# A change to a kernel

A Trainium2 kernel in raw Bass. Each change is traced through the code before it is run; then its result is given, and at the end why.

## The inputs

From the reference program:

~~~python
kernel_name = 'mk_adj_preln_d1_adj_r2_9347f2'
_drawn_inputs = setup_inputs
def setup_inputs(seed: int=0):
    np.random.seed(seed)
    _w = jnp.asarray
    def _rec_inputs():
        import jax
        import jax.numpy as jnp
        _gk = jax.random.key(seed)
        x = 7.22e-05 + 1 * jax.random.normal(jax.random.fold_in(_gk, 1), (32, 256, 512), jnp.float32)
        _a = jax.random.bernoulli(jax.random.fold_in(_gk, 2), 0.0078125, (32, 256, 256))
        _a = jnp.logical_or(_a, jnp.swapaxes(_a, -1, -2))
        _a = jnp.logical_or(_a, jnp.eye(256, dtype=bool))
        _af = _a.astype(jnp.float32)
        _af = _af * jax.random.uniform(jax.random.fold_in(_gk, 3), (32, 256, 256), jnp.float32, 0.05, 4.42607)
        adj = _af
        return (x, adj)
    x, adj = _rec_inputs()
    def _L0_gnn_setup():
        import jax, jax.numpy as jnp
        import numpy as np
        NUM_HEADS = 16
        key = jax.random.key(seed)
        ks = jax.random.split(key, 7)
        B, N, D = (16, 256, 512)
        return {'x': jax.random.normal(ks[0], (B, N, D), dtype=jnp.float32), 'spatial_encoding': jax.random.normal(ks[1], (B, N, N), dtype=jnp.float32), 'edge_encoding': jax.random.normal(ks[2], (B, N, N), dtype=jnp.float32), 'Wq': jax.random.normal(ks[3], (D, D), dtype=jnp.float32) * D ** (-0.5), 'Wk': jax.random.normal(ks[4], (D, D), dtype=jnp.float32) * D ** (-0.5), 'Wv': jax.random.normal(ks[5], (D, D), dtype=jnp.float32) * D ** (-0.5), 'Wo': jax.random.normal(ks[6], (D, D), dtype=jnp.float32) * D ** (-0.5)}
    _L0_gnn_all = _L0_gnn_setup()
    _L0_gnn_in = {k: v for k, v in _L0_gnn_all.items() if k in ('Wq', 'Wk', 'Wv', 'Wo')}
    del _L0_gnn_all
    return {'x': x, 'adj': adj, 'L0_gnn_Wq': _L0_gnn_in['Wq'], 'L0_gnn_Wk': _L0_gnn_in['Wk'], 'L0_gnn_Wv': _L0_gnn_in['Wv'], 'L0_gnn_Wo': _L0_gnn_in['Wo']}
def setup_inputs(seed=0):
    import zlib
    import numpy as np
    out = dict(_drawn_inputs(seed))
    spreads = {}
    factors = {'L0_gnn_Wq': 3.433, 'L0_gnn_Wk': 3.386}
    for name, (base, spread) in spreads.items():
        noise = np.random.default_rng([zlib.crc32(name.encode()), seed]).standard_normal(out[name].shape)
        drawn = base * np.exp(spread * noise) if base else spread * noise
        out[name] = jnp.asarray(drawn.astype(out[name].dtype))
    for name, factor in factors.items():
        out[name] = (out[name] * factor).astype(out[name].dtype)
    return out
~~~

## The kernel

This version passes the check below. Parts that the changes do not touch are left out, as marked.

~~~python
# ... lines 1 to 3 stand in the diff
F32 = mybir.dt.float32
F16 = mybir.dt.float16
I32 = mybir.dt.int32
ACT = mybir.ActivationFunctionType
ALU = mybir.AluOpType
AX = mybir.AxisListType
NB, N, D, H = 32, 256, 512, 16
HD = D // H
P = 128
NU = N // P
NC = D // P
HC = P // HD
NK = 3
EPS = 1e-5
H_UP = 10
W_UP = 14
DOWN = 2.0 ** -19
# ... lines 21 to 26 stand in the diff
    def __init__(self, i, off, prev, cur, nxt):
        self.i, self.off = i, off
        self.prev, self.cur, self.nxt = prev, cur, nxt
        self.first = i == 0 and off == -1 if isinstance(i, int) else False
    def batch(self, d):
        return 2 * self.i + (self.off + d)
    def par(self, d):
        return (self.off + d) % 2
    def half(self, d):
        return self.i + (self.off + d) // 2
    def has(self, d):
        return {-1: self.prev, 0: self.cur, 1: self.nxt}[d]
    def uses(self, j):
        return self.prev if j in (4, 5) else self.nxt
def emit(nc, x_d, adj_d, wq_d, wk_d, wv_d, wo_d, out_d):
    xv = x_d.rearrange("b (u p) d -> b p u d", p=P)
    av = adj_d.rearrange("b (u p) m -> b p u m", p=P)
    ov = out_d.rearrange("b (u p) d -> b p u d", p=P)
    ctx = ExitStack()
    with ctx:
        def sb(name, shape, dt=F32):
            return ctx.enter_context(nc.sbuf_tensor(name, shape, dt))
        def sem(name):
            return ctx.enter_context(nc.semaphore(name))
        ident = sb("ident", [P, P])
        head_mask = sb("head_mask", [P, HC])
        w_nat = sb("w_nat", [P, 4, NC, D])
        w_hi = sb("w_hi", [P, 4, NC, D], F16)
        w_lo = sb("w_lo", [P, 4, NC, D], F16)
# ... lines 56 to 66 left out
        xs = sb("xs", [P, 2, NU, D])
        xn = sb("xn", [P, NU, D])
        x_res = sb("x_res", [P, 2, NU, D])
        adj_raw = sb("adj_raw", [P, 2, NU, N])
        adj_s = sb("adj_s", [P, 2, NU, N])
# ... lines 72 to 79 left out
        ht_hi = sb("ht_hi", [P, 2, NC, N], F16)
        ht_lo = sb("ht_lo", [P, 2, NC, N], F16)
        q_hi = sb("q_hi", [P, NC, N], F16)
        q_lo = sb("q_lo", [P, NC, N], F16)
        k_hi = sb("k_hi", [P, NC, N], F16)
        k_lo = sb("k_lo", [P, NC, N], F16)
        k_sum = sb("k_sum", [P, NC])
        k_diag = sb("k_diag", [P, NC, HC], F16)
        q_stack = sb("q_stack", [NK * HD, 2, HC, NC, N], F16)
        k_stack = sb("k_stack", [NK * HD, 2, HC, NC, N], F16)
        v_sb = sb("v_sb", [P, 2, NU, D])
        logits = sb("logits", [P, 4, NU, N])
        probs = sb("probs", [P, 4, NU, N])
# ... lines 93 to 101 stand in the diff
        S_BANK, PT_BANK, PV_BANK, PJ_BANK, AUX_BANK = 0, 2, 4, 5, 7
        W_BANKS, TOP_COL = 4, P
        def max_bank(w):
            return PV_BANK if w < 3 else AUX_BANK
        waits_met = sem("waits_met")
        w_in = [sem(f"w_in{w}") for w in range(4)]
        x_in = [sem(f"x_in{i}") for i in range(2)]
        adj_in = [sem(f"adj_in{i}") for i in range(2)]
        xres_in = [sem(f"xres_in{i}") for i in range(2)]
        out_done = [sem(f"out_done{i}") for i in range(2)]
        q_stacked = sem("q_stacked")
        k_stacked = [sem(f"k_stacked{j}") for j in range(HC)]
# ... lines 114 to 129 left out
        xn_ready = sem("xn_ready")
        adj_scaled = sem("adj_scaled")
        adj_checked = sem("adj_checked")
# ... lines 133 to 135 left out
        pj_full = sem("pj_full")
        pj_hi = sem("pj_hi")
        pj_taken = [sem(f"pj_taken{i}") for i in range(2)]
        k_diag_ready = sem("k_diag_ready")
        scores_ready = sem("scores_ready")
        logits_ready = sem("logits_ready")
        probs_ready = sem("probs_ready")
# ... lines 143 to 151 stand in the diff
            if isinstance(value, int) and value <= 0:
                return
# ... lines 154 to 159 stand in the diff
            return (NJ // 2) * t.batch(1) + (j // 2 + 1)
        def full_step(t, j):
            if t.nxt:
                return 3 if j == 3 and not t.prev else 1
            return {4: 5, 5: 3}[j]
        def taken_step(t, j):
            if t.nxt:
                return 2 if j in (2, 3) and not t.prev else 1
            return 4
        def bank_free_at(t, j):
            return pj_taken_at(t, j) - (1 if t.nxt else 3)
        def aux_at(t, k):
            return 3 * t.batch(1) + (k + 3)
        def head(t, s):
            d = s // H
            return (d, s % H) if t.has(d) else (None, None)
# ... lines 176 to 179 left out
        def residual_steps(t):
            return (6, 8) if t is last else (10, 12)
        WO_STEP = 7
        first = Slot(0, -1, False, False, True)
        second = Slot(0, 0, False, True, True)
# ... lines 185 to 187 left out
        last = Slot(0, NB - 1, True, True, False)
        tail = Slot(0, NB, True, False, False)
        LOOPS = (NB - 2) // 2
        def run(eng, slot):
            slot(first)
            slot(second)
# ... lines 194 to 196 left out
            slot(last)
# ... lines 198 to 200 left out
        def _(sp):
            def load_w(w, w_d):
                sp.dma_start(w_nat[:, w], w_d.rearrange("(o p) k -> p o k", p=P)).then_inc(w_in[w], 16)
            sp.dma_start(xs[:, 0], xv[0]).then_inc(x_in[0], 16)
            load_w(0, wq_d)
            load_w(1, wk_d)
            load_w(2, wv_d)
            sp.dma_start(xs[:, 1], xv[1]).then_inc(x_in[1], 16)
            sp.dma_start(adj_raw[:, 0], av[0]).then_inc(adj_in[0], 16)
            load_w(3, wo_d)
            for i in range(2):
                sp.sem_inc(out_done[i], 16 * NU)
# ... lines 213 to 245 stand in the diff
            def wrap(t, d):
                b = t.batch(d)
                return b % NB
            run(sp, slot)
            for i in range(2):
                sp.wait_ge(out_done[i], 16 * NU * (NB // 2 + 1))
                sp.wait_ge(x_in[i], 16 * (NB // 2 + 1))
                sp.wait_ge(adj_in[i], 16 * (NB // 2 + (i == 0)))
        @block.gpsimd
        def _(pool):
            g = nc.gpsimd
            g.memset(ident[:], 0.0).then_inc(consts_set, 1)
            g.memset(minus_half[:], -0.5).then_inc(consts_set, 1)
            pool.wait_ge(consts_set, 2)
            g.affine_select(out=ident[:], in_=ident[:], compare_op=ALU.not_equal, fill=1.0, base=0,
# ... lines 261 to 263 left out
            def layernorm(t, d):
# ... lines 265 to 269 left out
                settle(pool)
                for u in range(NU):
                    g.tensor_scalar(xn[:, u, :], xs[:, t.par(d), u, :], neg_mean[:, u:u + 1],
                                    rstd[:, u:u + 1], ALU.add, ALU.mult).then_inc(xn_ready, 1)
            layernorm(first, 1)
            def scale_adj(t):
                pool.wait_ge(adj_in[t.par(1)], 16 * t.half(1) + 16)
                need(pool, logits_ready, NU * H * t.batch(0))
# ... lines 278 to 300 stand in the diff
                        pool.wait_ge(pj_hi, 4 * t.batch(1) + 4)
                        g.tensor_tensor(k_diag[:], k_sum[:].unsqueeze(2).broadcast_to([P, NC, HC]),
                                        head_mask[:].unsqueeze(1).broadcast_to([P, NC, HC]), ALU.mult)\
                         .then_inc(k_diag_ready, 1)
            run(pool, slot)
        @block.scalar
        def _(act):
# ... lines 308 to 312 left out
            def take_weight(w, kc, bank):
                act.wait_ge(wt_ready, NC * w + kc + 1)
                a.activation(w_hi[:, w, kc, :], ps[:, bank, :], ACT.Copy, scale=w_scale[:, w:w + 1])\
                 .then_inc(wt_hi_taken, 1)
            def take_h(t, d, k, full):
                act.wait_ge(aux_full, full)
                a.activation(ht_hi[:, t.par(d), 2 * k:2 * k + 2, :],
                             ps[:, AUX_BANK, :].rearrange("p (c n) -> p c n", c=2), ACT.Relu)\
                 .then_inc(aux_hi, 1)
            take_h(first, 1, 0, 1)
            take_weights(0)
            take_h(first, 1, 1, 2)
            take_weights(1)
            def exp_rows(t, s):
# ... lines 327 to 352 stand in the diff
                    need(act, q_stacked, 16 * NK * HC * t.batch(1))
                    if not t.first:
                        act.wait_ge(aux_full, aux_at(t, 2) - 3)
                a.activation(q_hi[:, 2 * g:2 * g + 2, :],
                             ps[:, PJ_BANK + g, :].rearrange("p (c n) -> p c n", c=2), ACT.Copy,
                             scale=-DOWN).then_inc(pj_hi, 1)
            def take_k(t, g):
                act.wait_ge(pj_full, pj_full_at(t, 2 + g))
                if g == 0:
                    need(act, scores_ready, H * t.batch(0) + HC if t.cur else 0)
                for c in range(2):
                    e = a.activation(k_hi[:, 2 * g + c, :], ps[:, PJ_BANK + g, N * c:N * c + N], ACT.Copy,
                                     scale=DOWN, accum_out=k_sum[:, 2 * g + c:2 * g + c + 1])
                e.then_inc(pj_hi, 1)
            def take_v(t, d, u):
                act.wait_ge(pj_full, NJ * t.batch(d) + (7 + u))
                if u == 0:
                    need(act, pv_done, NC * t.batch(d - 1))
                a.activation(v_sb[:, t.par(d), u, :], ps[:, PJ_BANK + u, :], ACT.Copy, scale=DOWN)\
# ... lines 372 to 378 stand in the diff
                        if s in (2, 4):
                            take_q(t, s // 2 - 1)
                        if s in (6, 8):
                            take_k(t, s // 2 - 3)
                        if s in take_h_steps(t):
                            k = take_h_steps(t).index(s)
                            take_h(t, 2, k, aux_at(t, k))
                        if s == 14:
                            take_v(t, 1, 0)
                    if t.first and s == 8:
                        take_weights(2)
                    if t is second and s - 1 in range(WO_STEP, WO_STEP + NC):
# ... lines 391 to 400 stand in the diff
            v = nc.vector
            v.memset(w_up[:], 2.0 ** W_UP).then_inc(consts_dve, 1)
            v.memset(head_mask[:], 0.0).then_inc(consts_dve, 1)
            dve.wait_ge(consts_dve, 2)
            v.memset(w_up[:, 1:2], K_UP * 2.0 ** W_UP).then_inc(consts_dve, 1)
            for j in range(HC):
                v.memset(head_mask[HD * j:HD * j + HD, j:j + 1], K_SUM_DOWN).then_inc(consts_dve, 1)
            dve.wait_ge(consts_dve, 3 + HC)
            def ln_sum(t, d):
                dve.wait_ge(x_in[t.par(d)], 16 * t.half(d) + 16)
                v.reduce_sum(x_sum[:], xs[:, t.par(d)], AX.X).then_inc(stat_step, 1)
            def ln_statistics(t, d, u):
                v.bn_stats(stats[:, u, :], xs[:, t.par(d), u, :]).then_inc(stat_step, 1)
            def ln_mean_var(t, d):
                step = (1 + 2 * NU) * t.batch(d)
                for u in range(NU):
                    dve.wait_ge(stat_step, step + (u + 2))
                    settle(dve)
                    v.bn_aggr(mean_var[:, u, :], stats[:, u, :]).then_inc(stat_step, 1)
                dve.wait_ge(stat_step, step + (1 + 2 * NU))
                v.tensor_scalar(neg_mean[:], x_sum[:], -1.0 / D, None, ALU.mult).then_inc(ln_stats, 1)
                v.tensor_scalar(var_s[:], mean_var[:, :, 1], EPS, 2.0 ** (-2 * H_UP), ALU.add, ALU.mult)\
# ... lines 423 to 427 left out
            def weight_row_max(w):
                dve.wait_ge(w_row_turned, w + 1)
                v.reduce_max(w_row_max[0:1, w:w + 1], ps[0:1, max_bank(w), 0:P], AX.X).then_inc(w_row_max_found, 1)
            def weight_scale(w):
                one, step = slice(w, w + 1), 3 * w
                dve.wait_ge(w_top_found, w + 1)
                v.tensor_scalar(w_top[:, one], ps[:, max_bank(w), TOP_COL + w:TOP_COL + w + 1],
# ... lines 435 to 439 left out
                v.reciprocal(w_inv[:, one], w_pow[:, one]).then_inc(scale_step, 1)
                dve.wait_ge(scale_step, step + 3)
                if w == 1:
                    v.tensor_scalar(sigma[:], w_pow[:, 0:1], w_pow[:, 1:2], 2.0 ** -(2 * UP + 4),
                                    ALU.mult, ALU.mult)
                    v.tensor_scalar(adj_scale[:], w_inv[:, 0:1], w_inv[:, 1:2], -2.0 * 2.0 ** (2 * UP + 4),
                                    ALU.mult, ALU.mult)
                if w == 3:
                    v.tensor_scalar(out_scale[:], w_pow[:, 2:3], w_pow[:, 3:4], 2.0 ** -(UP + W_UP),
                                    ALU.mult, ALU.mult)
                v.tensor_tensor(w_scale[:, one], w_inv[:, one], w_up[:, one], ALU.mult)\
# ... lines 451 to 455 left out
            def weight_chunk_rest(w, kc, bank):
                dve.wait_ge(wt_hi_taken, NC * w + kc + 1)
                v.scalar_tensor_tensor(out=w_lo[:, w, kc, :], in0=ps[:, bank, :],
                                       scalar=w_scale[:, w:w + 1], in1=w_hi[:, w, kc, :],
                                       op0=ALU.mult, op1=ALU.subtract).then_inc(wt_taken, 1)
            def take_h(t, d, k, n_hi):
                dve.wait_ge(aux_hi, n_hi)
                two = ps[:, AUX_BANK, :].rearrange("p (c n) -> p c n", c=2)
                v.scalar_tensor_tensor(out=ht_lo[:, t.par(d), 2 * k:2 * k + 2, :], in0=two, scalar=0.0,
                                       in1=ht_hi[:, t.par(d), 2 * k:2 * k + 2, :],
                                       op0=ALU.max, op1=ALU.subtract).then_inc(aux_taken, 1)
# ... lines 467 to 480 left out
            def logit_rows(t, s):
                d, h = head(t, s)
                if d is None:
                    return
                dve.wait_ge(scores_ready, H * t.batch(d) + (h + 1))
                if h == 0:
                    dve.wait_ge(adj_scaled, t.batch(d) + 1)
                need(dve, probs_ready, H * t.batch(d) + (h - 3))
                settle(dve)
                for u in range(NU):
                    v.tensor_tensor_reduce(out=logits[:, h % 4, u, :], in0=ps[:, S_BANK + h % 2, N * u:N * u + N],
# ... lines 492 to 522 stand in the diff
                hi, lo = (q_hi, q_lo) if j < 2 else (k_hi, k_lo)
                v.scalar_tensor_tensor(out=lo[:, 2 * g:2 * g + 2, :].rearrange("p c n -> p (c n)"),
                                       in0=ps[:, PJ_BANK + g, :], scalar=-DOWN if j < 2 else DOWN,
                                       in1=hi[:, 2 * g:2 * g + 2, :].rearrange("p c n -> p (c n)"),
                                       op0=ALU.mult, op1=ALU.subtract).then_inc(pj_taken[g], taken_step(t, j))
            def check_adj(t):
                dve.wait_ge(adj_in[t.par(1)], 16 * t.half(1) + 16)
                v.tensor_reduce(out=adj_max[:, t.par(1), :], in_=adj_raw[:, t.par(1)], axis=AX.X, op=ALU.max,
                                apply_absolute_value=True).then_inc(adj_checked, 1)
            def test_rows(t):
                dve.wait_ge(aux_full, aux_at(t, 2))
                dve.wait_ge(adj_checked, t.batch(1) + 1)
                v.scalar_tensor_tensor(out=some_qk[:, t.par(1)],
                                       in0=ps[:, AUX_BANK, 0:NU * H].rearrange("p (u h) -> p u h", u=NU),
                                       scalar=0.0,
                                       in1=adj_max[:, t.par(1), :].unsqueeze(2).broadcast_to([P, NU, H]),
                                       op0=ALU.not_equal, op1=ALU.max).then_inc(rows_tested, 1)
                dve.wait_ge(rows_tested, 2 * t.batch(1) + 1)
                dve.sem_inc(aux_taken, 1)
                v.tensor_scalar(some_qk[:, t.par(1)], some_qk[:, t.par(1)], 0.0, None, ALU.not_equal)\
                 .then_inc(rows_tested, 1)
            def residual(t, u):
                dve.wait_ge(pj_full, pj_full_at(t, 4 + u))
                dve.wait_ge(xres_in[t.par(-1)], 16 * t.half(-1) + 16)
                v.scalar_tensor_tensor(out=x_res[:, t.par(-1), u, :], in0=ps[:, PJ_BANK + u, :],
                                       scalar=out_scale[:, 0:1], in1=x_res[:, t.par(-1), u, :],
# ... lines 549 to 565 stand in the diff
                        if s == (5 if t.first else 1):
                            ln_statistics(t, 2, 0)
                        if s == (5 if t.first else 3):
                            ln_statistics(t, 2, 1)
                            ln_mean_var(t, 2)
                        if s in (2, 4, 6, 8):
                            take_qk(t, s // 2 - 1)
                        if s == (9 if t.first else 5):
                            check_adj(t)
                        if s in take_h_steps(t):
                            k = take_h_steps(t).index(s)
# ... lines 577 to 579 left out
                    if t.prev and s in residual_steps(t):
                        residual(t, residual_steps(t).index(s))
# ... lines 582 to 590 left out
                    if t is second:
# ... lines 592 to 602 left out
        def _(pe):
            mm, tr = nc.tensor.matmul, nc.tensor.transpose
            pe.wait_ge(ident_set, 1)
            def turn_h(t, d, k, n):
                pe.wait_ge(xn_ready, NU * (t.batch(d) + 1))
                need(pe, aux_taken, n - 1)
                for c in range(2):
                    for u in range(NU):
                        m = tr(ps[:, AUX_BANK, N * c + P * u:N * c + P * u + P],
                               xn[:, u, P * (2 * k + c):P * (2 * k + c) + P], ident[:])
                m.then_inc(aux_full, 1)
            def turn_weights(w, chunks=range(NC)):
                pe.wait_ge(w_in[w], 16)
                for kc in chunks:
                    n = NC * w + kc
                    need(pe, wt_taken, n - (W_BANKS - 1))
                    for o in range(NC):
                        m = tr(ps[:, n % W_BANKS, P * o:P * o + P], w_nat[:, w, o, P * kc:P * kc + P], ident[:])
                    m.then_inc(wt_ready, 1)
            def turn_max(w):
                pe.wait_ge(w_max_found, w + 1)
                need(pe, scale_step, 3 * w)
                if w == 3:
                    pe.wait_ge(aux_taken, aux_at(first, 2))
                tr(ps[0:1, max_bank(w), 0:P], w_max[:, w:w + 1], ident[:]).then_inc(w_row_turned, 1)
            def spread_max(w):
                pe.wait_ge(ones_set, 1)
                pe.wait_ge(w_row_max_found, w + 1)
                mm(ps[:, max_bank(w), TOP_COL + w:TOP_COL + w + 1], ones_row[:], w_row_max[0:1, w:w + 1],
                   start=True, stop=True).then_inc(w_top_found, 1)
            def turn_last_weights(kc):
                if kc < 2:
                    pe.wait_ge(pj_taken[kc], bank_free_at(second, 4 + kc))
                else:
                    pe.wait_ge(wt_taken, NC * 3 + kc - 1)
                for o in range(NC):
                    m = tr(ps[:, PJ_BANK + kc % 2, P * o:P * o + P], w_nat[:, 3, o, P * kc:P * kc + P], ident[:])
# ... lines 640 to 649 left out
            THREE = ((0, 0), (0, 1), (1, 0))
            W = (w_hi, w_lo)
            HT = (ht_hi, ht_lo)
            O = (o_hi, o_lo)
            def part_products(t, j):
                out = []
                g = j % 2
                if j < 4:
                    w = j // 2
                    for c in range(2):
                        steps = [(kc, a, b) for kc in range(NC) for a, b in THREE]
                        for i, (kc, a, b) in enumerate(steps):
                            fs = P * (2 * g + c)
                            out.append((ps[:, PJ_BANK + g, N * c:N * c + N], W[a][:, w, kc, fs:fs + P],
                                        HT[b][:, t.par(1), kc, :], i == 0, i == len(steps) - 1))
                elif j < 6:
                    steps = [(c, a, b) for c in range(NC) for a, b in THREE]
                    for i, (c, a, b) in enumerate(steps):
                        out.append((ps[:, PJ_BANK + g, :], O[a][:, t.par(-1), c, P * g:P * g + P],
                                    W[b][:, 3, c, :], i == 0, i == len(steps) - 1))
                else:
                    steps = [(kc, a, b) for kc in range(NC) for a, b in THREE]
                    for i, (kc, a, b) in enumerate(steps):
                        out.append((ps[:, PJ_BANK + g, :], HT[a][:, t.par(1), kc, P * g:P * g + P],
                                    W[b][:, 2, kc, :], i == 0, i == len(steps) - 1))
                return out
            def project_last(t, d, c):
                pe.wait_ge(o_split, NC * t.batch(d) + (c + 1))
                for u in range(NU):
                    if c == 0:
                        pe.wait_ge(pj_taken[u], bank_free_at(tail, 4 + u))
                    for k, (a, b) in enumerate(THREE):
                        m = mm(ps[:, PJ_BANK + u, :], O[a][:, t.par(d), c, P * u:P * u + P], W[b][:, 3, c, :],
                               start=(c == 0 and k == 0), stop=(c == NC - 1 and k == len(THREE) - 1))
                    if c == NC - 1:
                        m.then_inc(pj_full, full_step(tail, 4 + u))
            def project(t, s):
                j, part = s // 2, s % 2
                if not t.uses(j) or t is tail:
                    return
                if part == 0:
                    need(pe, pj_taken[j % 2], bank_free_at(t, j))
                    if j == 0:
                        pe.wait_ge(aux_taken, 2 if t.first else aux_at(t, 1) - 3)
                    if j == 4:
                        pe.wait_ge(o_split, NC * t.batch(0))
                    if t.first and j in (0, 2, 6):
                        pe.wait_ge(wt_taken, NC * (1 + {0: 0, 2: 1, 6: 2}[j]))
                    if t is second and j in (6, 7):
                        pe.wait_ge(wt_taken, NC * 3 + NC - 7 + j)
                products = part_products(t, j)
                half = len(products) // 2
                for o, l, r, start, stop in products[half * part:half * part + half]:
                    m = mm(o, l, r, start=start, stop=stop)
                if part == 1:
                    m.then_inc(pj_full, full_step(t, j))
            def scores(t, s):
                d, h = head(t, s)
                if d is None:
                    return
                c, j = h // HC, h % HC
                if h == 0:
                    pe.wait_ge(q_stacked, 16 * NK * HC * (t.batch(d) + 1))
                if h < HC:
                    pe.wait_ge(k_stacked[j], 16 * NK * (t.batch(d) + 1))
                need(pe, logits_ready, NU * (H * t.batch(d) + (h - 1)))
                for u in range(NU):
                    m = mm(ps[:, S_BANK + h % 2, N * u:N * u + N], q_stack[:, t.par(d), j, c, P * u:P * u + P],
                           k_stack[:, t.par(d), j, c, :], start=True, stop=True)
# ... lines 719 to 748 stand in the diff
                pe.wait_ge(aux_taken, aux_at(t, 2) - 1)
                for u in range(NU):
                    for c in range(NC):
                        m = mm(ps[:, AUX_BANK, H * u + HC * c:H * u + HC * c + HC],
                               q_hi[:, c, P * u:P * u + P], k_diag[:, c, :], start=True, stop=True)
                m.then_inc(aux_full, 1)
            def slot(t):
                for s in range(H):
# ... lines 757 to 762 left out
                    if t is second:
# ... lines 764 to 769 left out
                    if t.first and s == H - 2:
# ... lines 771 to 773 left out
                    elif s == H - 2:
                        scores(t, H)
                        scores(t, H + 1)
                    elif s == H - 1:
                        scores(t, H + 2)
                    if t is not last:
                        project(t, s)
                    elif s in (4, 5, 6, 7):
                        project(t, s + 4)
                    turn_probs(t, s)
                    if t.nxt:
                        if s in turn_h_steps(t):
                            k = turn_h_steps(t).index(s)
                            turn_h(t, 2, k, aux_at(t, k))
# ... lines 788 to 795 stand in the diff
                    if t is last and s in (9, 13):
                        project_last(t, 0, s // 13)
                    if t is tail and s in (1, 2):
                        project_last(t, -1, NC - 3 + s)
            run(pe, slot)
_INS = ["x", "adj", "L0_gnn_Wq", "L0_gnn_Wk", "L0_gnn_Wv", "L0_gnn_Wo"]
def kernel(**inputs):
    import numpy as _np
    import concourse.bacc as _bacc
    from concourse import mybir as _mybir
    from concourse.bass_utils import run_bass_kernel_spmd as _run
# ... lines 807 to 815 left out
~~~

## The check

Each version is built for the chip and then run in the instruction-level simulator with its race detector on. The run must end, and the outputs must be finite and agree with the reference within bounds. A version can fail by a data race, a semaphore race, a deadlock, NaN or inf, wrong values, a read of memory that it has not written, or a refusal by the build. The simulator fills memory that was never written with NaN and refuses most reads of bytes that still belong to an earlier tile.

## Change 1, to the kernel above

~~~diff
--- before.py
+++ after.py
@@ -1,3 +1,4 @@
+import math
 import concourse.bass as bass
 from concourse import mybir
 from contextlib import ExitStack
@@ -21,6 +22,10 @@
 UP = H_UP + W_UP - 19
 K_UP = 16.0 * D ** -0.5
 K_SUM_DOWN = 1.0 / N
+XJ = (0, 2)
+YJ = tuple(j for j in range(HC) if j not in XJ)
+NX, NY = len(XJ), len(YJ)
+EXP_UP = 14.0 * math.log(2.0)
 JOBS = ("q01", "q23", "k01", "k23", "o0", "o1", "v0", "v1")
 NJ = len(JOBS)
 class Slot:
@@ -93,9 +98,16 @@
         row_min = sb("row_min", [P, 2, NU, H])
         row_sum = sb("row_sum", [P, 2, NU, H])
         some_qk = sb("some_qk", [P, 2, NU, H])
-        some = sb("some", [P, 4, NU])
-        recip = sb("recip", [P, 4, NU])
-        probs_t = sb("probs_t", [P, 8, NU, N])
+        some = sb("some", [P, NU, HC])
+        exp_bias = sb("exp_bias", [P, 4, NU])
+        recip = sb("recip", [P, NU, HC])
+        norm = sb("norm", [P, 2, NU, P])
+        norm_t = sb("norm_t", [P, N])
+        o_norm = sb("o_norm", [P, 2, N])
+        probs_t = sb("probs_t", [P, 2, NY, NU, N])
+        p16 = sb("p16", [P, NX, 2, NU * N], F16)
+        pt16 = sb("pt16", [P, 2, NX, 4 * NU, P], F16)
+        v16 = sb("v16", [P, 2, 2, NX, NU, NC, HD], F16)
         o_hi = sb("o_hi", [P, 2, NC, N], F16)
         o_lo = sb("o_lo", [P, 2, NC, N], F16)
         ps = ctx.enter_context(nc.psum_tensor("ps", [P, 8, 512], F32))
@@ -143,9 +155,17 @@
         pt_full = sem("pt_full")
         pt_taken = [sem(f"pt_taken{i}") for i in range(2)]
         pv_done = sem("pv_done")
+        p_hi = sem("p_hi")
+        p_split = sem("p_split")
+        pt16_in = [[sem(f"pt16_in{i}{k}") for k in range(NX)] for i in range(2)]
+        v16_ready = sem("v16_ready")
         rows_tested = sem("rows_tested")
-        recip_ready = sem("recip_ready")
-        probs_scaled = sem("probs_scaled")
+        bias_ready = sem("bias_ready")
+        norm_step = sem("norm_step")
+        norm_ready = sem("norm_ready")
+        norm_turned = sem("norm_turned")
+        norm_taken = sem("norm_taken")
+        o_ready = sem("o_ready")
         o_hi_ready = sem("o_hi_ready")
         o_split = sem("o_split")
         def need(eng, s, value):
@@ -154,6 +174,14 @@
             eng.wait_ge(s, value)
         def settle(eng):
             eng.sem_inc(waits_met, 1)
+        def by_dma(h):
+            return NX * (h // HC) + XJ.index(h % HC)
+        def by_pe(h):
+            return NY * (h // HC) + YJ.index(h % HC)
+        def turned_before(t, d, h):
+            if h % HC in XJ:
+                return p_split, NC * NX * t.batch(d) + by_dma(h) - NX + 1
+            return pt_full, NC * NY * t.batch(d) + by_pe(h) - NY + 1
         def pj_full_at(t, j):
             return NJ * t.batch(1) + (j + 1)
         def pj_taken_at(t, j):
@@ -213,33 +241,47 @@
             def stack(t, dst, blk, part, j, signal):
                 sp.dma_start(dst[HD * blk:HD * blk + HD, t.par(1), j],
                              part[HD * j:HD * j + HD]).then_inc(signal, 16)
+            def turn(t, h):
+                if not t.cur or h % HC not in XJ:
+                    return
+                c, k = h // HC, XJ.index(h % HC)
+                sp.wait_ge(p_split, NC * NX * t.batch(0) + by_dma(h) + 1)
+                settle(sp)
+                need(sp, pv_done, NC * t.batch(0) + (c - 1))
+                settle(sp)
+                sp.dma_start_transpose(pt16[:, c % 2, k], p16[:, k].rearrange("p l n -> p (l n)"))\
+                  .then_inc(pt16_in[c % 2][k], 16)
             def slot(t):
-                if t.nxt:
-                    sp.wait_ge(xn_ready, NU * t.batch(2))
-                    sp.dma_start(xs[:, t.par(3)], xv[wrap(t, 3)]).then_inc(x_in[t.par(3)], 16)
-                    need(sp, adj_scaled, t.batch(1))
-                    need(sp, adj_checked, t.batch(1))
-                    sp.dma_start(adj_raw[:, t.par(2)], av[wrap(t, 2)]).then_inc(adj_in[t.par(2)], 16)
-                if t.cur:
-                    sp.wait_ge(out_done[t.par(0)], 16 * NU * t.half(0) + 16 * NU)
-                    sp.dma_start(x_res[:, t.par(0)], xv[t.batch(0)]).then_inc(xres_in[t.par(0)], 16)
-                if t.nxt:
-                    need(sp, scores_ready, H * t.batch(0))
-                    sp.wait_ge(pj_hi, 4 * t.batch(1) + 2)
-                    for blk in (0, 1):
+                for s in range(H):
+                    turn(t, s)
+                    if s == 0 and t.nxt:
+                        sp.wait_ge(xn_ready, NU * t.batch(2))
+                        sp.dma_start(xs[:, t.par(3)], xv[wrap(t, 3)]).then_inc(x_in[t.par(3)], 16)
+                        need(sp, adj_scaled, t.batch(1))
+                        need(sp, adj_checked, t.batch(1))
+                        sp.dma_start(adj_raw[:, t.par(2)], av[wrap(t, 2)]).then_inc(adj_in[t.par(2)], 16)
+                    if s == 0 and t.cur:
+                        sp.wait_ge(out_done[t.par(0)], 16 * NU * t.half(0) + 16 * NU)
+                        sp.dma_start(x_res[:, t.par(0)], xv[t.batch(0)]).then_inc(xres_in[t.par(0)], 16)
+                    if s in (5, 6) and t.nxt:
+                        if s == 5:
+                            need(sp, scores_ready, H * t.batch(0))
+                        sp.wait_ge(pj_hi, 4 * t.batch(1) + 2)
                         for j in range(HC):
-                            stack(t, q_stack, blk, q_hi, j, q_stacked)
-                    for g in range(2):
-                        sp.wait_ge(pj_taken[g], pj_taken_at(t, g))
-                    for j in range(HC):
-                        stack(t, q_stack, 2, q_lo, j, q_stacked)
-                    for g in range(2):
-                        sp.wait_ge(pj_taken[g], pj_taken_at(t, 2 + g))
-                    for j in range(HC):
+                            stack(t, q_stack, s - 5, q_hi, j, q_stacked)
+                    if s == 7 and t.nxt:
+                        for g in range(2):
+                            sp.wait_ge(pj_taken[g], pj_taken_at(t, g))
+                        for j in range(HC):
+                            stack(t, q_stack, 2, q_lo, j, q_stacked)
+                    if s in (9, 10, 11, 12) and t.nxt:
+                        if s == 9:
+                            for g in range(2):
+                                sp.wait_ge(pj_taken[g], pj_taken_at(t, 2 + g))
                         for blk, part in enumerate((k_hi, k_lo, k_hi)):
-                            stack(t, k_stack, blk, part, j, k_stacked[j])
-                if t.prev:
-                    for u in range(NU):
+                            stack(t, k_stack, blk, part, s - 9, k_stacked[s - 9])
+                    if s in (13, 14) and t.prev:
+                        u = s - 13
                         sp.wait_ge(pj_taken[u], pj_taken_at(t, 4 + u))
                         sp.dma_start(ov[t.batch(-1)][:, u, :], x_res[:, t.par(-1), u, :])\
                           .then_inc(out_done[t.par(-1)], 16)
@@ -278,23 +320,46 @@
                 settle(pool)
                 g.tensor_scalar(adj_s[:, t.par(1)], adj_raw[:, t.par(1)], adj_scale[:, 0:1], 1.0,
                                 ALU.mult, ALU.mult).then_inc(adj_scaled, 1)
-            def scale_probs(t, s):
+            def split_probs(t, s):
                 d, h = head(t, s)
-                if d is None:
+                if d is None or h % HC not in XJ:
                     return
-                pool.wait_ge(recip_ready, 2 * (H * t.batch(d) + (h + 1)))
+                k = XJ.index(h % HC)
+                pool.wait_ge(p_hi, NC * NX * t.batch(d) + by_dma(h) + 1)
                 settle(pool)
+                g.tensor_tensor(p16[:, k, 1], probs[:, h % 4].rearrange("p u n -> p (u n)"), p16[:, k, 0],
+                                ALU.subtract).then_inc(p_split, 1)
+            def take_o(t, d, c):
+                pool.wait_ge(o_hi_ready, NC * t.batch(d) + (c + 1))
+                settle(pool)
+                g.tensor_tensor(o_lo[:, t.par(d), c, :], o_norm[:, c % 2], o_hi[:, t.par(d), c, :],
+                                ALU.subtract).then_inc(o_split, 1)
+            def split_v(t):
                 for u in range(NU):
-                    e = g.tensor_scalar(probs[:, h % 4, u, :], probs[:, h % 4, u, :], recip[:, h % 4, u:u + 1],
-                                        some[:, h % 4, u:u + 1], ALU.mult, ALU.mult)
-                e.then_inc(probs_scaled, 1)
+                    pool.wait_ge(pj_taken[u], (NJ // 2) * (t.batch(0) + 1))
+                need(pool, pv_done, NC * (t.batch(0) - 1) + 1)
+                settle(pool)
+                for k, j in enumerate(XJ):
+                    v_of = v_sb[:, t.par(0)].rearrange("p u (c j d) -> p u c j d", c=NC, j=HC)[:, :, :, j, :]
+                    n = 2 * NX * t.batch(0) + 2 * k
+                    g.tensor_scalar(v16[:, t.par(0), 0, k], v_of, 1.0, 1.0, ALU.mult, ALU.mult).then_inc(v16_ready, 1)
+                    pool.wait_ge(v16_ready, n + 1)
+                    settle(pool)
+                    g.tensor_tensor(v16[:, t.par(0), 1, k], v_of, v16[:, t.par(0), 0, k], ALU.subtract)\
+                     .then_inc(v16_ready, 1)
             def slot(t):
                 if t.first:
                     pool.wait_ge(scales_ready, 2)
                 for s in range(H):
                     if s == 0 and t.nxt:
                         scale_adj(t)
-                    scale_probs(t, s + 1)
+                    if s == 2 and t.cur:
+                        split_v(t)
+                    if s in (0, 4) and t.prev:
+                        take_o(t, -1, NC - 2 + s // 4)
+                    if s % 4 == 0 and s >= 8 and t.cur:
+                        take_o(t, 0, s // 4 - 2)
+                    split_probs(t, s + 1)
                     if s == 4 and t.nxt:
                         layernorm(t, 2)
                     if s == 9 and t.nxt:
@@ -327,26 +392,40 @@
                 d, h = head(t, s)
                 if d is None:
                     return
-                need(act, pt_full, H * t.batch(d) + (h - 3))
+                need(act, *turned_before(t, d, h))
+                act.wait_ge(bias_ready, H * t.batch(d) + (h + 1))
                 for u in range(NU):
-                    act.wait_ge(logits_ready, NU * H * t.batch(d) + (NU * h + u + 1))
                     e = a.activation(probs[:, h % 4, u, :], logits[:, h % 4, u, :], ACT.Exp,
-                                     bias=row_min[:, t.par(d), u, h:h + 1], scale=-1.0,
+                                     bias=exp_bias[:, h % 4, u:u + 1], scale=-1.0,
                                      accum_out=row_sum[:, t.par(d), u, h:h + 1])
                 e.then_inc(probs_ready, 1)
+            def round_probs(t, s):
+                d, h = head(t, s)
+                if d is None or h % HC not in XJ:
+                    return
+                c, k = h // HC, XJ.index(h % HC)
+                act.wait_ge(probs_ready, H * t.batch(d) + (h + 1))
+                need(act, pt16_in[(c + 1) % 2][k], 16 * (2 * t.batch(d) + (c + 1) // 2))
+                a.activation(p16[:, k, 0], probs[:, h % 4].rearrange("p u n -> p (u n)"), ACT.Copy)\
+                 .then_inc(p_hi, 1)
             def take_probs_t(t, s):
                 d, h = head(t, s)
-                if d is None or h % 4 == 3:
+                if d is None or h % HC not in YJ:
                     return
-                act.wait_ge(pt_full, H * t.batch(d) + (h + 1))
-                need(act, pv_done, NC * t.batch(d) + (h // HC - 1))
-                a.activation(probs_t[:, h % 8], ps[:, PT_BANK + h % 2, :].rearrange("p (m n) -> p m n", m=NU),
-                             ACT.Copy).then_inc(pt_taken[h % 2], 1)
+                c, k, n = h // HC, YJ.index(h % HC), by_pe(h)
+                act.wait_ge(pt_full, NC * NY * t.batch(d) + n + 1)
+                need(act, pv_done, NC * t.batch(d) + (c - 1))
+                a.activation(probs_t[:, c % 2, k], ps[:, PT_BANK + n % 2, :].rearrange("p (m n) -> p m n", m=NU),
+                             ACT.Copy).then_inc(pt_taken[n % 2], 1)
+            def take_norm(t, d, c):
+                act.wait_ge(norm_turned, NC * t.batch(d) + (c + 1))
+                need(act, o_ready, NC * t.batch(d) + c)
+                a.activation(norm_t[:], ps[:, PV_BANK, N:2 * N], ACT.Copy).then_inc(norm_taken, 1)
             def take_o(t, d, c):
-                act.wait_ge(pv_done, NC * t.batch(d) + (c + 1))
+                act.wait_ge(o_ready, NC * t.batch(d) + (c + 1))
                 if c == 0:
                     act.wait_ge(pj_full, NJ * t.batch(d) + 6)
-                a.activation(o_hi[:, t.par(d), c, :], ps[:, PV_BANK, 0:N], ACT.Copy).then_inc(o_hi_ready, 1)
+                a.activation(o_hi[:, t.par(d), c, :], o_norm[:, c % 2], ACT.Copy).then_inc(o_hi_ready, 1)
             def take_q(t, g):
                 act.wait_ge(pj_full, pj_full_at(t, g))
                 if g == 0:
@@ -372,7 +451,16 @@
                  .then_inc(pj_taken[u], 1)
             def slot(t):
                 for s in range(H):
+                    if s == 2 and t.prev:
+                        take_norm(t, -1, NC - 1)
+                    if s % 4 == 2 and s >= 4 and t.cur:
+                        take_norm(t, 0, s // 4 - 1)
+                    if s in (0, 4) and t.prev:
+                        take_o(t, -1, NC - 2 + s // 4)
+                    if s % 4 == 0 and s >= 8 and t.cur:
+                        take_o(t, 0, s // 4 - 2)
                     take_probs_t(t, s - 1)
+                    round_probs(t, s + 1)
                     if s == 0 and t.cur:
                         take_v(t, 0, 1)
                     if t.nxt:
@@ -391,10 +479,6 @@
                         kc = s - 1 - WO_STEP
                         take_weight(3, kc, PJ_BANK + kc % 2)
                     exp_rows(t, s + 2)
-                    if s == 2 and t.prev:
-                        take_o(t, -1, NC - 1)
-                    if s % 4 == 2 and s >= 4 and t.cur:
-                        take_o(t, 0, s // 4 - 1)
             run(act, slot)
         @block.vector
         def _(dve):
@@ -492,31 +576,37 @@
                                            in1=adj_s[:, t.par(d), u, :], scale=sigma[:, 0:1], scalar=3e38,
                                            op0=ALU.add, op1=ALU.min,
                                            accum_out=row_min[:, t.par(d), u, h:h + 1]).then_inc(logits_ready, 1)
-            def take_probs_t(t, s):
-                d, h = head(t, s)
-                if d is None or h % 4 != 3:
-                    return
-                dve.wait_ge(pt_full, H * t.batch(d) + (h + 1))
-                need(dve, pv_done, NC * t.batch(d) + (h // HC - 1))
-                v.tensor_copy(probs_t[:, h % 8], ps[:, PT_BANK + h % 2, :].rearrange("p (m n) -> p m n", m=NU))\
-                 .then_inc(pt_taken[h % 2], 1)
-            def invert(t, s):
+            def bias_rows(t, s):
                 d, h = head(t, s)
                 if d is None:
                     return
-                if h == 0:
+                dve.wait_ge(logits_ready, NU * (H * t.batch(d) + (h + 1)))
+                settle(dve)
+                v.tensor_scalar(exp_bias[:, h % 4, :], row_min[:, t.par(d), :, h], EXP_UP, None, ALU.add)\
+                 .then_inc(bias_ready, 1)
+            def invert(t, d, c):
+                if c == 0:
                     dve.wait_ge(rows_tested, 2 * (t.batch(d) + 1))
-                dve.wait_ge(probs_ready, H * t.batch(d) + (h + 1))
-                need(dve, probs_scaled, H * t.batch(d) + (h - 3))
+                dve.wait_ge(probs_ready, H * t.batch(d) + HC * (c + 1))
+                need(dve, norm_turned, NC * t.batch(d) + (c - 1))
                 settle(dve)
-                v.reciprocal(recip[:, h % 4, :], row_sum[:, t.par(d), :, h]).then_inc(recip_ready, 1)
-                v.scalar_tensor_tensor(out=some[:, h % 4, :], in0=row_min[:, t.par(d), :, h], scalar=0.0,
-                                       in1=some_qk[:, t.par(d), :, h], op0=ALU.not_equal, op1=ALU.max)\
-                 .then_inc(recip_ready, 1)
+                hs, n = slice(HC * c, HC * c + HC), NC * t.batch(d) + c
+                v.reciprocal(recip[:], row_sum[:, t.par(d), :, hs]).then_inc(norm_step, 1)
+                v.scalar_tensor_tensor(out=some[:], in0=row_min[:, t.par(d), :, hs], scalar=0.0,
+                                       in1=some_qk[:, t.par(d), :, hs], op0=ALU.not_equal, op1=ALU.max)\
+                 .then_inc(norm_step, 1)
+                dve.wait_ge(norm_step, 2 * n + 2)
+                settle(dve)
+                wide = [P, NU, HC, HD]
+                v.tensor_tensor(norm[:, c % 2].rearrange("p u (j d) -> p u j d", j=HC),
+                                recip[:].unsqueeze(3).broadcast_to(wide), some[:].unsqueeze(3).broadcast_to(wide),
+                                ALU.mult).then_inc(norm_ready, 1)
             def take_o(t, d, c):
-                dve.wait_ge(o_hi_ready, NC * t.batch(d) + (c + 1))
-                v.tensor_tensor(o_lo[:, t.par(d), c, :], ps[:, PV_BANK, 0:N], o_hi[:, t.par(d), c, :],
-                                ALU.subtract).then_inc(o_split, 1)
+                dve.wait_ge(norm_taken, NC * t.batch(d) + (c + 1))
+                dve.wait_ge(pv_done, NC * t.batch(d) + (c + 1))
+                need(dve, o_split, NC * t.batch(d) + (c - 1))
+                settle(dve)
+                v.tensor_tensor(o_norm[:, c % 2], ps[:, PV_BANK, 0:N], norm_t[:], ALU.mult).then_inc(o_ready, 1)
             def take_qk(t, j):
                 dve.wait_ge(pj_hi, 4 * t.batch(1) + (j + 1))
                 g = j % 2
@@ -549,17 +639,14 @@
                                        op0=ALU.mult, op1=ALU.add).then_inc(pj_taken[u], taken_step(t, 4 + u))
             def slot(t):
                 for s in range(H):
-                    take_probs_t(t, s - 1)
-                    if t is second or t is last:
-                        logit_rows(t, s + 2)
-                        invert(t, s + 1)
-                    else:
-                        invert(t, s + 1)
-                        logit_rows(t, s + 2)
+                    logit_rows(t, s + 2)
+                    if s % 4 == 3 and t.cur:
+                        invert(t, 0, s // 4)
                     if s == 3 and t.prev:
                         take_o(t, -1, NC - 1)
                     if s % 4 == 3 and s >= 4 and t.cur:
                         take_o(t, 0, s // 4 - 1)
+                    bias_rows(t, s + 2)
                     if t.nxt:
                         if s == (5 if t.first else 0):
                             ln_sum(t, 2)
@@ -719,30 +806,48 @@
                 m.then_inc(scores_ready, 1)
             def turn_probs(t, s):
                 d, h = head(t, s)
-                if d is None:
+                if d is None or h % HC not in YJ:
                     return
-                pe.wait_ge(probs_scaled, H * t.batch(d) + (h + 1))
-                need(pe, pt_taken[h % 2], (H // 2) * t.batch(d) + h // 2)
+                pe.wait_ge(probs_ready, H * t.batch(d) + (h + 1))
+                n = by_pe(h)
+                need(pe, pt_taken[n % 2], (NC * NY // 2) * t.batch(d) + n // 2)
                 for mh in range(NU):
                     for u in range(NU):
-                        m = tr(ps[:, PT_BANK + h % 2, N * mh + P * u:N * mh + P * u + P],
+                        m = tr(ps[:, PT_BANK + n % 2, N * mh + P * u:N * mh + P * u + P],
                                probs[:, h % 4, u, P * mh:P * mh + P], ident[:])
                 m.then_inc(pt_full, 1)
-            def values(t, d, c):
-                for i in range(2):
-                    pe.wait_ge(pt_taken[i], (H // 2) * t.batch(d) + 2 * (c + 1))
-                need(pe, o_split, NC * t.batch(d) + c)
+            def turn_norm(t, d, c):
+                pe.wait_ge(norm_ready, NC * t.batch(d) + (c + 1))
+                need(pe, o_ready, NC * t.batch(d) + c)
                 if t is second and c == 0:
                     pe.wait_ge(scale_step, 3 * 2 + 1)
+                for u in range(NU):
+                    m = tr(ps[:, PV_BANK, N + P * u:N + P * u + P],
+                           norm[:, c % 2, u, :], ident[:])
+                m.then_inc(norm_turned, 1)
+            def values(t, d, c):
+                for k in range(NX):
+                    pe.wait_ge(pt16_in[c % 2][k], 16 * (2 * t.batch(d) + (c // 2 + 1)))
+                for i in range(2):
+                    need(pe, pt_taken[i], (NC * NY // 2) * t.batch(d) + (NY * (c + 1) + 1 - i) // 2)
+                pe.wait_ge(norm_taken, NC * t.batch(d) + (c + 1))
                 if c == 0:
                     for u in range(NU):
                         pe.wait_ge(pj_taken[u], (NJ // 2) * (t.batch(d) + 1))
+                    pe.wait_ge(v16_ready, 2 * NX * (t.batch(d) + 1))
                 for mh in range(NU):
                     for j in range(HC):
-                        h = HC * c + j
-                        m = mm(ps[HD * j:HD * j + HD, PV_BANK, 0:N],
-                               v_sb[:, t.par(d), mh, HD * h:HD * h + HD], probs_t[:, h % 8, mh, :],
-                               start=(mh == 0), stop=(mh == NU - 1))
+                        o = ps[HD * j:HD * j + HD, PV_BANK, 0:N]
+                        if j in YJ:
+                            h = HC * c + j
+                            m = mm(o, v_sb[:, t.par(d), mh, HD * h:HD * h + HD],
+                                   probs_t[:, c % 2, YJ.index(j), mh, :], start=(mh == 0), stop=(mh == NU - 1))
+                            continue
+                        k = XJ.index(j)
+                        for i, (a, b) in enumerate(THREE):
+                            m = mm(o, v16[:, t.par(d), a, k, mh, c, :],
+                                   pt16[:, c % 2, k, 2 * NU * b + mh:2 * NU * b + mh + NU + 1:NU, :],
+                                   start=(mh == 0 and i == 0), stop=(mh == NU - 1 and i == len(THREE) - 1))
                 m.then_inc(pv_done, 1)
             def row_test(t):
                 pe.wait_ge(k_diag_ready, t.batch(1) + 1)
@@ -788,8 +893,12 @@
                         if s == (13 if t.first else 12):
                             row_test(t)
                     if s == 1 and t.prev:
+                        turn_norm(t, -1, NC - 1)
+                    if t.cur and s >= 4 and s % 4 == 1:
+                        turn_norm(t, 0, s // 4 - 1)
+                    if s == 2 and t.prev:
                         values(t, -1, NC - 1)
-                    if t.cur and s >= 4 and s % 4 == 1:
+                    if t.cur and s >= 4 and s % 4 == 2:
                         values(t, 0, s // 4 - 1)
                     if t is second and s in range(WO_STEP, WO_STEP + NC):
                         turn_last_weights(s - WO_STEP)
~~~

### Trace

1. Hunks in order.
 - Imports and constants: `XJ = (0, 2)`, `YJ = (1, 3)`, NX = NY = 2, `EXP_UP` = 14 ln 2.
 - Buffers: `some` and `recip` reshaped. `exp_bias`, `norm`, `norm_t`, `o_norm`, `p16`, `pt16` and `v16` are new, and `probs_t` becomes [P,2,2,2,256].
 - Semaphores: `recip_ready` and `probs_scaled` go. `p_hi`, `p_split`, `pt16_in`, `v16_ready`, `bias_ready`, `norm_*` and `o_ready` arrive. Helpers `by_dma`, `by_pe`, `turned_before`.
 - SP: `turn` (DMA transpose), with the old transfers spread over steps.
 - Pool: `scale_probs` becomes `split_probs`; `take_o` and `split_v` are new.
 - ACT: `exp_rows` uses `exp_bias`; `round_probs` and `take_norm` are new; `take_o` reads `o_norm`.
 - DVE: `bias_rows`, `invert` per chunk, and `take_o` multiplies PSUM by `norm_t`.
 - PE: `turn_probs` for YJ only, `turn_norm` into PV_BANK columns 256..511, `values` mixed fp32/fp16 and one step later.

2. Space, in bytes per partition. Weights 65536; xs, xn, x_res 20480; adj 8192; ht 8192; q/k 8192; stacks 32768; v_sb 8192; logits and probs 16384; o_hi/o_lo 8192; probs_t 8192; p16 4096; pt16 8192; v16 4096; norm, norm_t, o_norm 5120; ident 512. The sum is 206336. Printed small tensors add about 1 KiB. The Trainium skill's SBUF page leaves about 208 KiB, 212992 bytes. The unprinted allocations (lines 56 to 66, 72 to 79) must fit in some 5.6 KiB; the names seen in use (`w_max`, `stats`, `mean_var`, `x_sum`) are small. An exact total cannot be formed, but no overflow shows.

3. Does the exponent scaling hold? `exp(-logit + row_min + 14 ln 2)` is at most about 2^14, below fp16's 65504. `row_sum` carries the same factor, so `reciprocal` cancels it. `row_min` stays unmodified for the `not_equal` test, since the shift goes to `exp_bias`. The low part of p is at most about 8 and fp16 holds it well. `v_sb` carries UP = 5 bits and stays in the hundreds. The kept products hi·hi, hi·lo, lo·hi lose only lo·lo. Values agree.

4. Transpose indexing. `p16[:, k]` flattens to 1024 columns, block index 4l + 2u + mh. The matmul takes `2*NU*b + mh : ... + NU + 1 : NU`: for b=1, mh=1 that is 5:8:2, blocks 5 and 7, which are l=1, mh=1, u=0 and 1. Correct. The stationary `v16[:, par, a, k, mh, c, :]` is [P,32], matching `v_of` laid out u, c, d.
 Engine rules: fp16, 128 partitions, SBUF destination, issued from SP. All transposes come from SP, so the two-stream corruption named by the Trainium skill's DMA page does not arise. The builder's acceptance of the [P,8,128] destination cannot be read here.

5. Reuse of `p16` and `pt16`. `round_probs` waits `pt16_in[(c+1)%2][k] >= 16*(2b+(c+1)//2)`. With c=0 it wants 2b on parity 1, all odd chunks of earlier batches. c=1 wants 2b+1 on parity 0, c=2 wants 2b+1 on parity 1, c=3 wants 2b+2 on parity 0. Each is exactly the transpose of chunk c−1. Pool writes the low half only after `p_hi`, so that wait covers it too. `turn` needs `pv_done >= 4b+c-1`, the end of chunk c−2, which last used `pt16[c%2]`. Each `pt16_in` semaphore therefore has one DMA in flight. Closed.

6. Reuse of `probs[h%4]`. For h=4, `turned_before` gives p_split ≥ 4·2·b + 2−2+1, head 0's split. For h=5, pt_full ≥ 8b + 2−2+1, head 1's turn. ACT's own rounding read precedes `p_split`. Heads 0 to 3 of batch 0 give values ≤ 0, which `need` skips. `exp_bias[h%4]` and `logits[h%4]`: DVE waits `probs_ready` for head h−4 in `logit_rows(h)` before `bias_rows(h)`. ACT no longer waits `logits_ready`, but `bias_ready` follows DVE's wait on both rows. Closed.

7. PV_BANK now holds both norm and products. Could ACT, DVE and PE meet there? `turn_norm(c)` needs `o_ready >= 4b+c`, DVE's read of chunk c−1. `take_norm` waits `norm_turned`. `values` waits `norm_taken`, so ACT has finished. DVE `take_o` waits `pv_done`. The next PE write waits `o_ready`. One engine at a time.
 Starts: each j owns one quadrant, with start only on its first product; clearing the bank's bits there leaves the norm data, already copied. The early use of PV by weight maxima is covered by `pe.wait_ge(scale_step, 3 * 2 + 1)`, moved into `turn_norm`, the new first PV write. `norm_t` is rewritten only after `o_ready`.

8. `norm`, `recip`, `row_sum`. `recip` and `some` are waited through `norm_step >= 2n+2` before the broadcast product. `norm[c%2]` waits chunk c−2's turn. `row_sum` of one parity is rewritten two batches later, after a `bias_ready` that follows `invert` in DVE order. Layout: norm's columns are (j,d), so the transpose lands at partition 32j+d, column 128u+row, the layout of the products.

9. `o_norm` and `o_split`. DVE needs `o_split >= 4b+c-1`, Pool's read of chunk c−2, itself after ACT's `o_hi_ready`. Pool reads only SBUF. `o_hi` at c=0 still waits `pj_full` 8b+6, and Pool's `o_lo` inherits that through `o_hi_ready`.

10. `split_v`. It waits `pj_taken[u] >= 4(b+1)`, the same count as `values`, reached by ACT's `take_v(t, 0, 1)` at step 0 while Pool waits at step 2. `v16_ready` rises 4 per batch; inner waits are 4b+1 and 4b+3, and PE waits 4(b+1). v16 of one parity was last read by batch b−2, ended at pv_done 4(b−1); the wait is one more, already met at step 2 of the prior slot. Closed.

11. Does any engine wait on a later step? Chunk 0 in a middle slot: `invert` DVE 3, `turn_norm` PE 5, `take_norm` ACT 6, `values` PE 6, `take_o` DVE 7, ACT 8, Pool 8. `values` at 6 needs SP turns 0 and 2 and ACT copies at 2 and 4. `bias_rows(9)` at DVE 7 sits behind `take_o`, which needs only PE 6 and ACT 6. `round_probs(12)` at ACT 11 needs SP 8; SP 7 waits DVE step 4. `round_probs(14)` at ACT 13 needs SP 10; SP 9 waits DVE step 8. Head 0 of the next batch at ACT 15 needs SP 12.
 Chunk 2: DVE 11, PE 13 and 14, DVE 15, then ACT and Pool step 0. Chunk 3: DVE 15, PE 1 and 2, DVE 3, ACT and Pool 4. Head 15 is copied by `take_probs_t(t, -1)` at step 0. No cycle.

12. Ends. In `last`, `project_last` at 9 and 13 needs Pool 8 and 12. In `tail`, PE step 1 needs Pool step 0; step 2 issues `values` before `project_last`, which waits Pool 4, which needs ACT 4, DVE 3 and that `values`. First slot: `turn` and `invert` are guarded by `t.cur`, and head 0 reaches `round_probs` at step 15. Closed. Some PE and DVE scheduling lines are left out; they are unchanged.

13. SP stacks: `pj_hi` precedes q_hi, `pj_taken` of q precedes q_lo, `pj_taken` of k precedes all k parts; counts per batch remain 16·12 on `q_stacked` and 16·3 on each `k_stacked[j]`. The `scores_ready` wait still precedes the first overwrite.

14. No fault was found. The riskiest new access is the shared PV_BANK, closed by `pe.wait_ge(norm_taken, ...)` and `need(pe, o_ready, ...)`. What remains uncertain is builder acceptance of the transpose and the total space. The forecast is a pass.

Verdict before the run: it passes the check (chance of passing: 75 in 100).

### Result

The version passed the check. It also gave the right result on a Trainium2 chip.

## Why change 1 passed

A near version deadlocked:

~~~text
DeadlockException: Deadlock detected!
simulate(): machine quiescent with 9 timeline(s) still parked — deadlock:
  Core 0: PL waits for ACT, ACT waits for DVE, DVE waits for PL.
  The program has branches, so an instruction said to be still to come may never run.
  Core 0: PL is stuck at I-673 (EventSemaphore, just before kernel.py:335): o_hi_ready (Sem166) is 3 and must be >= 4. ACT I-1181 (Activation, kernel.py:428) adds 1 on each pass of its loop, and ACT is stuck in that loop at I-1235; 9 more instructions would add to it.
[cut]
~~~

From that version to this one:

~~~diff
--- before.py
+++ after.py
@@ -356,6 +356,6 @@
                     if s == 2 and t.cur:
                         split_v(t)
-                    if s == 4 and t.prev:
-                        take_o(t, -1, NC - 1)
+                    if s in (0, 4) and t.prev:
+                        take_o(t, -1, NC - 2 + s // 4)
                     if s % 4 == 0 and s >= 8 and t.cur:
                         take_o(t, 0, s // 4 - 2)
@@ -456,6 +456,6 @@
                     if s % 4 == 2 and s >= 4 and t.cur:
                         take_norm(t, 0, s // 4 - 1)
-                    if s == 4 and t.prev:
-                        take_o(t, -1, NC - 1)
+                    if s in (0, 4) and t.prev:
+                        take_o(t, -1, NC - 2 + s // 4)
                     if s % 4 == 0 and s >= 8 and t.cur:
                         take_o(t, 0, s // 4 - 2)
~~~

The easiest place to break is the hand-over of each normalised chunk from DVE to ACT and Pool. Chunk 2's `o_norm` is written by DVE at step 15, so its readers fall in the next slot's step 0. The calls `take_o(t, 0, s // 4 - 2)` cover only chunks 0 and 1, at steps 8 and 12. On both engines `if s in (0, 4) and t.prev:` with `take_o(t, -1, NC - 2 + s // 4)` supplies chunks 2 and 3, so `o_hi_ready` and `o_split` each rise by four per batch.

The near version called only chunk 3 there. ACT therefore added 3 in batch 0, while Pool's chunk 3 call waits for 4; the message prints exactly "is 3 and must be >= 4". Pool had raised `o_split` to 2. The printed part of the message does not name DVE's wait; it is likely chunk 0 of batch 1, where `need(dve, o_split, NC * t.batch(d) + (c - 1))` asks for 3. ACT then likely waits for DVE's output, which closes the printed cycle.

The deciding rule comes from the code: a cumulative wait counts every chunk, so each chunk needs its call.

The trace in hindsight. The forecast was right. Step 11 decided it: it placed chunk 2 at "DVE 15, then ACT and Pool step 0" and chunk 3 at step 4, of which the near version lacked the first; step 12 carried this into `tail`. Step 10 is false in one clause: the wait "is one more, already met at step 2 of the prior slot". `pv_done` reaches 4(b−1) there; the extra one comes from chunk 0 of batch b−1 at PE step 6. That is still before Pool's step 2 of batch b, so the closure stands. Step 11 is also false where it says that DVE's `take_o` at step 7 "needs only PE 6 and ACT 6": its `need(dve, o_split, ...)` also asks for chunk 2 of the batch before, which Pool takes at step 0. That is the wait on which DVE likely stuck in the near version; in this version Pool's step 0 call meets it.

Steps 2 and 4 left space and acceptance of the transpose open, and step 12 rested on left-out lines. The simulator pass settles both for the build, and the chip result settles them there.

To carry over. When a pipelined change moves a per-chunk step across a slot boundary, list which chunk each engine handles at each step, and check that every chunk is called once on every engine whose cumulative semaphore counts it.
